# A change to a kernel

A Trainium2 kernel in raw Bass. Each change is traced through the code before it is run; then its result is given, and at the end why.

## The inputs

From the reference program:

~~~python
kernel_name = 'mk_recurrent_d2_jaxref_r8_d9c046'
~~~

The reference program's inputs, by name, type and shape:

~~~text
L0_attn_x: float32 [4, 1024, 128]
L0_attn_Wq: float32 [128, 128]
L0_attn_bq: float32 [128]
L0_attn_Wk: float32 [128, 128]
L0_attn_bk: float32 [128]
L0_attn_Wv: float32 [128, 128]
L0_attn_bv: float32 [128]
L0_attn_Wo: float32 [128, 128]
L0_attn_bo: float32 [128]
L0_attn_rel_table: float32 [255, 8]
L0_ffn_gate_w: float32 [128, 8]
L0_ffn_gate_b: float32 [8]
L0_ffn_expert_w: float32 [8, 128, 128]
L0_ffn_expert_b: float32 [8, 128]
L1_attn_Wq: float32 [128, 128]
L1_attn_Wk: float32 [128, 128]
L1_attn_Wv: float32 [128, 128]
L1_attn_Wo: float32 [128, 128]
L1_attn_lq1: float32 [8]
L1_attn_lk1: float32 [8]
L1_attn_lq2: float32 [8]
L1_attn_lk2: float32 [8]
L1_ffn_router_w: float32 [8, 128]
L1_ffn_w1: float32 [8, 256, 128]
L1_ffn_b1: float32 [8, 256]
L1_ffn_w2: float32 [8, 128, 256]
L1_ffn_b2: float32 [8, 128]
~~~

## The kernel

This version passes the check below. Parts that the changes do not touch are left out, as marked.

~~~python
import concourse.bass as bass
from concourse import mybir
from collections import namedtuple
from contextlib import ExitStack
import numpy as np
F32 = mybir.dt.float32
BF16 = mybir.dt.bfloat16
ALU = mybir.AluOpType
ACT = mybir.ActivationFunctionType
AX = mybir.AxisListType
P = 128
B, S, D = 4, 1024, 128
T = B * S
GROUP = 512
GT = GROUP // P
GROUPS = T // GROUP
H = 16
DH = 8
PAIRS = H // 2
NB = S // P
# ... lines 21 to 23 left out
ROWS = SLOTS * DH
# ... lines 25 to 27 left out
CH = 4
HALF = P // 2
CQ = HALF // CH
# ... lines 31 to 34 left out
LAMBDA_INIT = 0.8 - 0.6 * float(np.exp(-0.3 * 6))
EPS = 1e-5
SCALE = float(DH) ** -0.5
BIG = 1e30
CLAMP = 1e18
UNITS = 2 * NB
MR_, XR = 3, 3
ER = 2
QR = 3
AHEAD = 2 * NB
def position_table_rows(rel):
    y = np.arange(YW)
    out = [rel[np.clip(HALF * a + MAXLEN - 1 - (y - Y0), 0, 2 * MAXLEN - 2)].T for a in range(2) for _ in range(SLOTS)]
    return np.concatenate(out, 0)
Step = namedtuple("Step", "kind u jb part n need first last", defaults=(None,) * 6)
def block_order(layer, u):
    k = u % NB
    return k if layer == 0 else (NB - 1 - k // 2 if k % 2 == 0 else k // 2)
# ... lines 53 to 118 stand in the diff
        ring = {"max": "max", "maxt": "max", "near": "act", "mb": "act", "exp": "act", "nsub": "nsub", "nexp": "nexp"}.get(it.kind)
        if ring:
            it = it._replace(n=count[ring])
            count[ring] += 1
            made[it.kind, it.u, it.jb, it.part] = it.n
        if it.kind == "exp":
# ... lines 125 to 127 left out
            it = it._replace(need=made["far", it.u, it.jb])
        elif it.kind == "nmax":
            it = it._replace(need=made["near", it.u, it.jb, it.part])
        elif it.kind == "nsub":
            it = it._replace(need=made["mb", it.u, None, 3])
        elif it.kind == "nexp":
            it = it._replace(need=made["nsub", it.u, it.jb, it.part])
        elif it.kind == "av":
            near = is_near(layer, block_order(layer, it.u), it.jb)
            it = it._replace(need=made["nexp", it.u, it.jb, CH - 1] if near else made["exp", it.u, it.jb, it.part],
                             n=None if near else made["far", it.u, it.jb])
        elif it.kind == "ocopy" and layer == 1:
            it = it._replace(need=made["far", it.u, block_order(layer, it.u)])
        plan.append(it)
    return plan, count
def build(nc, ins, out):
    ctx = ExitStack()
    with ctx:
        def sb(name, shape, dt=F32):
            return ctx.enter_context(nc.sbuf_tensor(name, shape, dt))
        def sem(name):
            return ctx.enter_context(nc.semaphore(name))
        def dram(name, shape, dt=F32):
            return nc.dram_tensor(name, shape, dt, kind="Internal").ap()
# ... lines 152 to 158 stand in the diff
        rel_t = sb("rel_t", [KD, YW], BF16)
        col = sb("col", [P, 5])
        bk2 = sb("bk2", [P, 2])
        bv = sb("bv", [P, D])
        bo = sb("bo", [1, D])
        ones_row = sb("ones_row", [1, P])
        add3 = sb("add3", [KM, P], BF16)
        gate_b = sb("gate_b", [P, E])
        lam_in = sb("lam_in", [P, 4, DH])
        lam_w = sb("lam_w", [P, 2, DH])
        lam_s = sb("lam_s", [P, 4])
        w = {}
        for n in ("q", "k", "v", "o"):
            for layer in range(2):
# ... lines 173 to 179 stand in the diff
        VV = sb("VV", [P, 2, NB, 168])
        newton = sb("newton", [P, 8])
        x_mid = dram("x_mid", (T, D))
        g_dram = dram("g_dram", (T, D))
        qk_dram = dram("qk_dram", (3, B, 3, D, S), BF16)
        v_dram = [dram("v_dram0", (T, H * (DH + 1))), dram("v_dram1", (T, PAIRS * (2 * DH + 1)))]
        weights_in = sem("weights_in")
        waited = sem("waited")
        sp_waited = sem("sp_waited")
        setup_done = sem("setup_done")
        lam_exp = sem("lam_exp")
        lam_sum = sem("lam_sum")
# ... lines 192 to 197 stand in the diff
        rel_p2 = setup_sb("rel_p2", [KD, YW], BF16)
        loads = [
            (eye[:, :], ins["eye"]), (mask_f[:, :, :], ins["mask"]), (rank[:, :, :], ins["rank"]),
            (levels[:, :], ins["levels"]), (rel_f[:, :], ins["rel"]), (col[:, 0:4], ins["cols"]),
# ... lines 202 to 206 left out
        with nc.Block() as block:
            @block.sync
            def _(sp):
                for dst, src in loads:
                    sp.dma_start(dst, src).then_inc(weights_in, 16)
            @block.gpsimd
            def _(pool):
                pool.memset(QS[:, :, :, :, :], 0.0)
                pool.memset(QP[:, :, :, :], 0.0)
                pool.memset(KS[:, :, :, :, :], 1.0)
                pool.memset(ones_row[:, :], 1.0)
                pool.memset(add3[0:KD, :], 0.0)
# ... lines 219 to 226 stand in the diff
            def _(dve):
                dve.wait_ge(weights_in, LOADED)
                dve.tensor_copy(eye_b[:, :], eye[:, :])
                dve.tensor_copy(mask_b[:, :, :], mask_f[:, :, :])
# ... lines 231 to 249 left out
            def _(act):
# ... lines 251 to 254 left out
        def rsqrt(dve, y, v, n):
# ... lines 256 to 260 left out
            for _ in range(3):
# ... lines 262 to 264 left out
                dve.tensor_tensor(t, t, v, ALU.mult)
                dve.drain()
                dve.scalar_tensor_tensor(y, t, 1.5, y, ALU.add, ALU.mult)
            dve.drain()
# ... lines 269 to 274 stand in the diff
            stats = local("stats", [P, GT, 6])
            mv = local("mv", [P, GT, 2])
            var = local("var", [P, GT])
            rstd = local("rstd", [P, GT])
            XN = local("XN", [P, GT, P])
            XT = local("XT", [P, 2, GROUP])
# ... lines 281 to 286 stand in the diff
            OH = local("OH", [P, 2, GT, E])
            MX = local("MX", [P, 4, GT])
            C = local("C", [P, 2, GT, E])
            odds = local("odds", [P, GT])
# ... lines 291 to 296 left out
            x_in, x_free = sem(n + "x_in"), sem(n + "x_free")
            xn_ready, xt_psum, xt_ready = sem(n + "xn_ready"), sem(n + "xt_psum"), sem(n + "xt_ready")
            proj_psum, proj_used = sem(n + "proj_psum"), sem(n + "proj_used")
            f_ready, p1_ready, r_ready, p2_ready = (sem(n + s) for s in ("f_ready", "p1_ready", "r_ready", "p2_ready"))
            parts_ready, v_ready, qk_stored, v_stored = (sem(n + s) for s in ("parts_ready", "v_ready", "qk_stored", "v_stored"))
            logits_psum, c_ready, ct_psum, ct_ready, bias_psum, bias_used = (
                sem(n + s) for s in ("logits_psum", "c_ready", "ct_psum", "ct_ready", "bias_psum", "bias_used"))
            diff_ready, odds_ready = sem(n + "diff_ready"), sem(n + "odds_ready")
            hid_psum, hid_ready = sem(n + "hid_psum"), sem(n + "hid_ready")
            y_psum, y_used = sem(n + "y_psum"), sem(n + "y_used")
            acc_ready, ge_ready, g_ready, g_stored = (sem(n + s) for s in ("acc_ready", "ge_ready", "g_ready", "g_stored"))
            expert_in = sem(n + "expert_in")
            if layer == 0:
                exp_w = local("exp_w", [P, E, P])
                expert_loads = [(exp_w[:, :, :], ins["expert_w"])]
            else:
                w1 = local("w1", [P, E, FF])
                b1 = local("b1", [P, E, 2])
# ... lines 315 to 321 stand in the diff
            def steps(body, g, p, experts=True, front=True, gate=True):
                for e in range(E):
                    if experts:
                        body("expert", g, p, e)
# ... lines 326 to 329 left out
            def run(eng, body):
                steps(body, -1, 1, experts=False, gate=False)
                steps(body, 0, 0, gate=False)
                with eng.Fori(0, GROUPS // 2 - 1) as pair:
                    steps(body, 2 * pair + 1, 1)
                    steps(body, 2 * pair + 2, 0)
                steps(body, GROUPS - 1, 1, front=False)
                body("gate", GROUPS - 1, 1, None)
            with nc.Block() as block:
# ... lines 339 to 344 stand in the diff
                                           ALU.subtract).then_inc(r_ready, 1)
                        pool.wait_ge(p2_ready, f + 1)
                        pool.tensor_tensor(PARTS[:, 2, 0:streams, :], FR[:, 0:streams, :], PARTS[:, 1, 0:streams, :],
                                           ALU.subtract).then_inc(parts_ready, 1)
# ... lines 349 to 352 left out
                        parts(f)
                    parts(GROUPS - 1)
                @block.sync
# ... lines 356 to 362 stand in the diff
                        for s in range(streams):
                            sp.dma_start(qk_dram[s][b][:, :, span].rearrange("r f s -> f r s"), PARTS[:, :, s, :]).then_inc(qk_stored, 16)
                    def store_gate(f):
                        sp.wait_ge(g_ready, f + 1)
# ... lines 367 to 372 stand in the diff
                    with sp.Fori(1, B) as b:
                        for c in range(2):
                            store_v(2 * b + c)
# ... lines 376 to 379 left out
                    sp.wait_ge(v_stored, 16 * GROUPS + 1)
                    sp.wait_ge(qk_stored, 16 * streams * GROUPS + 1)
                    sp.wait_ge(g_stored, 16 * GROUPS + 1)
                @block.scalar
                def _(act):
                    if layer == 0:
                        act.wait_ge(setup_done, 2)
                    def body(kind, f, p, k):
                        if kind == "expert" and layer == 1:
                            if k == 0 and type(f) is int and f == 0:
                                act.wait_ge(expert_in, 16 * len(expert_loads))
                            for h in range(2):
                                act.wait_ge(hid_psum, f * 2 * E + 2 * k + h + 1)
                                act.activation(HM[:, k % 2, h, :], bank[:, HB + h, :], ACT.Gelu,
# ... lines 394 to 397 left out
                        if kind == "front" and k == 1:
                            act.wait_ge(xt_psum, f + 1)
                            act.activation(XT[:, p, :], bank[:, SMALL, :], ACT.Copy).then_inc(xt_ready, 1)
# ... lines 401 to 407 left out
                        if kind == "front" and k == 6:
                            act.wait_ge(ct_psum, f + 1)
                            act.activation(CT[:, :], bank[0:E, SMALL, :], ACT.Copy).then_inc(ct_ready, 1)
# ... lines 411 to 415 left out
                def _(pe):
# ... lines 417 to 421 left out
                    def hidden(g, p, e):
                        for h in range(2):
                            pe.wait_ge(hid_ready, g * 2 * E + 2 * e + h + 1)
                            pe.matmul(bank[:, HB + h, :], w1[:, e, h * P:(h + 1) * P], XT[:, p, :],
                                      start=True, stop=True).then_inc(hid_psum, 1)
                    def body(kind, f, p, k):
                        if kind == "expert":
                            if k == 0 and type(f) is int and f == 0:
                                pe.wait_ge(expert_in, 16 * len(expert_loads))
                            if layer == 1:
# ... lines 432 to 435 left out
                                elif not (type(f) is int and f == GROUPS - 1):
# ... lines 437 to 469 left out
                        if kind == "front" and k == 6:
                            pe.wait_ge(c_ready, f + 1)
                            for t in range(GT):
                                last = pe.transpose(bank[0:E, SMALL, t * P:(t + 1) * P], C[:, p, t, :], eye[:, :])
                            last.then_inc(ct_psum, 1)
                        if kind == "front" and k == 7:
                            pe.wait_ge(ct_ready, f + 1)
                            for t in range(GT):
                                last = pe.matmul(bank[:, SMALL, t * P:(t + 1) * P], CT[:, t * P:(t + 1) * P],
# ... lines 479 to 482 left out
                def _(dve):
# ... lines 484 to 488 left out
                    dve.sem_inc(v_stored, 1)
                    dve.sem_inc(g_stored, 1)
                    def spread(a):
                        return a[:, :, None].broadcast_to([P, GT, E])
                    def pick(scores, best, one_hot):
                        dve.tensor_reduce(best, scores, AX.X, ALU.max)
                        dve.drain()
                        dve.tensor_tensor(SEL[:, :, :], scores, spread(best), ALU.is_equal)
# ... lines 497 to 501 left out
                        dve.tensor_tensor(one_hot, SEL[:, :, :], spread(MX[:, 3, :]), ALU.is_equal)
# ... lines 503 to 520 left out
                    def take_projections(f):
                        for s in range(streams):
                            dve.wait_ge(proj_psum, 3 * f + min(s, 1) + 1)
                            src = bank[:, QB + min(s, 1), :]
# ... lines 525 to 532 left out
                        dve.drain()
                        dve.sem_inc(f_ready, 1)
                        dve.wait_ge(proj_psum, 3 * f + 3)
                        dve.wait_ge(v_stored, 16 * f + 1)
# ... lines 537 to 546 stand in the diff
                    def route(f, p):
                        dve.wait_ge(logits_psum, f + 1)
                        lp = bank[:, SMALL, 0:GT * E].rearrange("p (t e) -> p t e", e=E)
                        if layer == 0:
# ... lines 551 to 563 left out
                    def router_weights(f, p):
# ... lines 565 to 570 left out
                        dve.tensor_tensor(LG[:, :, :], OH[:, 0, :, :], spread(MX[:, 1, :]), ALU.mult)
                        dve.drain()
                        dve.tensor_tensor(L2[:, :, :], OH[:, 1, :, :], spread(MX[:, 2, :]), ALU.mult)
                        dve.drain()
                        dve.tensor_tensor(C[:, p, :, :], LG[:, :, :], L2[:, :, :], ALU.add).then_inc(c_ready, 1)
                    def body(kind, f, p, k):
                        if kind == "expert":
                            dve.drain()
                            dve.wait_ge(y_psum, f * E + k + 1)
                            for t in range(GT):
                                last = dve.scalar_tensor_tensor(ACC[:, p, t, :], bank[:, YB + k % 2, t * P:(t + 1) * P],
# ... lines 582 to 602 left out
                        if kind == "front" and k == 7:
                            dve.wait_ge(bias_psum, f + 1)
                            dve.tensor_copy(ACC[:, p, :, :], bank[:, SMALL, :].rearrange("p (t d) -> p t d", t=GT))\
                               .then_inc(bias_used, 1)
                    run(dve, body)
        def attention_stage(layer, x_src, dst, stage):
            plan, count = attention_plan(layer)
            NMAX, NACT, NFAR, NSUB, NNEXP = (count[k] for k in ("max", "act", "far", "nsub", "nexp"))
            n = f"a{layer}_"
            def local(name, shape, dt=F32):
                return stage.enter_context(nc.sbuf_tensor(f"{n}{name}", shape, dt))
# ... lines 614 to 619 stand in the diff
            MP = local("MP", [H, 2, 3, P], BF16)
            MR = local("MR", [H, P])
            OS = local("OS", [P, 512])
            RC = local("RC", [P, H])
            ON = local("ON", [P, H, 2 * DH])
            OD = local("OD", [P, PAIRS, 2 * DH])
            OQ = local("OQ", [P, PAIRS, 2 * DH])
            SS = local("SS", [P, PAIRS])
            RS = local("RS", [P, PAIRS])
# ... lines 629 to 633 left out
            kv_in = [sem(n + f"kv_in{i}") for i in range(2)]
            q_in = [sem(n + f"q_in{i}") for i in range(QR)]
            m_in = [sem(n + f"m_in{i}") for i in range(QR)]
            max_psum, max_used = sem(n + "max_psum"), sem(n + "max_used")
            pm_ready = sem(n + "pm_ready")
            m_ready, m_psum, m_split = sem(n + "m_ready"), sem(n + "m_psum"), sem(n + "m_split")
            act_psum, act_done, av_done = sem(n + "act_psum"), sem(n + "act_done"), sem(n + "av_done")
            nsub_done, nexp_done, av_last = sem(n + "nsub_done"), sem(n + "nexp_done"), sem(n + "av_last")
            o_copied, ob_psum, o_normed, ot_psum, ot_ready, s_psum = (
                sem(n + s) for s in ("o_copied", "ob_psum", "o_normed", "ot_psum", "ot_ready", "s_psum"))
            misc_used = sem(n + "misc_used")
            xg_in = [sem(n + f"xg_in{i}") for i in range(2)]
            final_done = sem(n + "final_done")
            stored = [sem(n + f"stored{i}") for i in range(2)]
            VD = DH * (1 + layer)
            VH = H if layer == 0 else PAIRS
# ... lines 650 to 652 left out
            RING = [len(range(i, UNITS, QR)) for i in range(QR)]
            PAIRS_OF_BATCHES = B // 2
            x_v = x_src.rearrange("(c u p) d -> c u p d", u=UNITS, p=P)
            g_v = g_dram.rearrange("(c u p) d -> c u p d", u=UNITS, p=P)
            d_v = dst.rearrange("(c u p) d -> c u p d", u=UNITS, p=P)
            v_v = v_dram[layer].rearrange("(c b j p) d -> c b p j d", b=2, j=NB, p=P)
            qk_v = qk_dram.rearrange("s (c b) r (h d) i -> s c b r h d i", b=2, d=DH)
            SB, AV, MISC = MR_, 6, 7
            def ring_wait(eng, count, per_pair, c, k, ring, before):
                eng.wait_ge(count, c * per_pair + max(k - ring + 1, 0) + before)
            def block_of(u):
                return block_order(layer, u)
            def near(u, jb):
                return is_near(layer, block_of(u), jb)
            def near_buffer(u, jb):
                return SN[:, u % 2, jb - block_of(u) + 1, :, :]
            def chunk_of(a, part):
                return a.rearrange("p h (a c q) -> p h a c q", a=2, c=CH)[:, :, :, part, :]
            def as_near(a):
                return a.rearrange("p (h a q) -> p h a q", h=H, a=2)
            def kblock(rows, u, jb, pair):
                side = 1 if layer == 0 and jb > block_of(u) + 1 else 0
                return KS[0:rows, u // NB, side, pair, jb * P:(jb + 1) * P]
            def near_scores(pe, dst_bank, rows, u, jb, c):
                q = u % QR
                view = dst_bank.rearrange("p (h a q) -> p h a q", h=H, a=2)
                for pair in range(PAIRS):
# ... lines 680 to 700 left out
            with nc.Block() as block:
                @block.sync
                def _(sp):
                    def load_q(c, u):
                        r, i0 = u % QR, block_of(u) * P
                        ring_wait(sp, o_copied, UNITS, c, u, QR, AHEAD)
                        sp.sem_inc(sp_waited, 1)
                        for s0, ns, part in QRUNS:
                            src = qk_v[0, c, u // NB, part].rearrange("(p h) d i -> h d p i", h=2)
                            for s in range(s0, s0 + ns):
                                for hh in range(2):
                                    row = hh * ROWS + s * DH
                                    sp.dma_start(QS[row:row + DH, r, :, hh, :], src[hh][:, :, i0:i0 + P]).then_inc(q_in[r], 16)
# ... lines 714 to 720 left out
                    def load_kv(c, lb):
                        sp.wait_ge(o_copied, c * UNITS + NB * lb + AHEAD - NB)
                        for v in range(2 - layer):
                            for s in range(SLOTS):
                                for hh in range(2):
                                    row = hh * ROWS + s * DH
                                    src = qk_v[1 + v, c, lb, KPART[s]].rearrange("(p h) d i -> h d p i", h=2)[hh]
                                    sp.dma_start(KS[row:row + DH, lb, v, :, :], src).then_inc(kv_in[lb], 16)
                        sp.dma_start(VV[:, lb, :, 0:VH * (VD + 1)], v_v[c][lb]).then_inc(kv_in[lb], 16)
                    with sp.Fori(0, PAIRS_OF_BATCHES) as c:
# ... lines 731 to 734 left out
                        for it in plan:
                            u = it.u
                            if it.kind == "msplit":
                                sp.wait_ge(m_split, c * UNITS + u + 1)
# ... lines 739 to 746 left out
                            if it.kind == "final":
                                sp.wait_ge(final_done, c * UNITS + u + 1 + 2)
                                sp.sem_inc(sp_waited, 1)
                                sp.dma_start(d_v[c][u // NB * NB + block_of(u)], XO[:, u % 2, :]).then_inc(stored[u % 2], 16)
                    for r in range(2):
                        sp.wait_ge(stored[r], 16 * B * NB // 2 + 1)
                @block.gpsimd
                def _(pool):
                    def load_xg(c, u):
                        r, row = u % 2, u // NB * NB + block_of(u)
                        pool.wait_ge(final_done, c * UNITS + u + 1)
# ... lines 758 to 760 left out
                    with pool.Fori(0, PAIRS_OF_BATCHES) as c:
                        load_xg(c, 0)
                        load_xg(c, 1)
                        for it in plan:
                            if it.kind == "nsub":
                                pool.wait_ge(act_done, c * NACT + it.need + 1 + XR)
                                sn = as_near(near_buffer(it.u, it.jb)[:, it.part, :])
                                pool.tensor_tensor(sn, sn, chunk_of(MB[:, :, :], it.part), ALU.add).then_inc(nsub_done, 1)
# ... lines 769 to 771 left out
                def _(act):
                    with act.Fori(0, PAIRS_OF_BATCHES) as c:
                        for it in plan:
                            kind, u, jb, part = it.kind, it.u, it.jb, it.part
                            if kind in ("near", "mb", "exp"):
                                act.wait_ge(act_psum, c * NACT + it.n + 1)
                                src = bank[:, SB + it.n % XR, :]
                            if kind == "near":
                                act.activation(near_buffer(u, jb)[:, part, :], src, ACT.Copy).then_inc(act_done, 1)
                            elif kind == "mb":
                                act.activation(MB[:, 4 * part:4 * part + 4, :].rearrange("p h i -> p (h i)"), src, ACT.Copy)\
                                   .then_inc(act_done, 1)
                            elif kind == "exp":
                                if part == 0:
                                    ring_wait(act, av_done, NFAR, c, it.need, ER, ER)
                                act.activation(EX[:, it.need % ER, part * 512:(part + 1) * 512], src, ACT.Exp, scale=SCALE)\
                                   .then_inc(act_done, 1)
                            elif kind == "nexp":
                                act.wait_ge(nsub_done, c * NSUB + it.need + 1)
                                sn = near_buffer(u, jb)[:, part, :]
                                act.activation(sn, sn, ACT.Exp, scale=SCALE).then_inc(nexp_done, 1)
                            elif kind == "ocopy":
                                if layer == 0:
                                    act.wait_ge(av_last, c * UNITS + u + 1)
                                else:
                                    act.wait_ge(av_done, c * NFAR + it.need + 1 + ER)
                                act.activation(OS[:, :], bank[:, AV, :], ACT.Copy).then_inc(o_copied, 1)
                            elif kind == "oturned":
                                act.wait_ge(ot_psum, c * UNITS + u + 1)
                                act.activation(OT[:, :], bank[:, MISC, 0:P], ACT.Copy).then_inc(ot_ready, 1)
                @block.tensor
                def _(pe):
                    with pe.Fori(0, PAIRS_OF_BATCHES) as c:
                        misc = [0]
                        seen = None
                        def misc_bank():
                            pe.wait_ge(misc_used, c * 3 * UNITS + misc[0] + 1)
                            misc[0] += 1
                        for it in plan:
                            kind, u, jb, part = it.kind, it.u, it.jb, it.part
                            r = u % QR
                            if kind in ("max", "near") and seen != u:
                                seen = u
                                pe.wait_ge(q_in[r], QD * (RING[r] * c + u // QR + 1))
                                if u % NB == 0:
                                    pe.wait_ge(kv_in[u // NB], KVD * (c + 1))
                            if kind in ("max", "maxt"):
                                ring_wait(pe, max_used, NMAX, c, it.n, MR_, MR_)
                                mb = bank[:, it.n % MR_, :]
                            if kind in ("near", "mb", "exp"):
                                ring_wait(pe, act_done, NACT, c, it.n, XR, XR)
                                eb = bank[:, SB + it.n % XR, :]
                            if kind == "max" and layer == 0:
                                far_scores(pe, mb, KD, u, jb, part).then_inc(max_psum, 1)
                            elif kind == "near":
                                near_scores(pe, eb, KD, u, jb, part).then_inc(act_psum, 1)
                            elif kind == "max":
                                h0, heads = part
                                j0, j1 = jb * 512, min((jb + 1) * 512, (block_of(u) + 1) * P)
                                width, diagonal = j1 - j0, j1 == (block_of(u) + 1) * P
                                for k in range(heads):
                                    h = h0 + k
                                    last = pe.matmul(mb[:, k * width:(k + 1) * width], QS[0:KD, r, h // 2, h % 2, :],
                                                     KS[0:KD, u // NB, 0, h // 2, j0:j1], start=k == 0,
                                                     stop=not diagonal, skip_group_check=True)
                                if diagonal:
                                    out_m = mb[:, 0:heads * width].rearrange("p (h j) -> p h j", h=heads)
                                    last = pe.matmul(out_m[:, :, width - P:width], eye_b[:, :],
                                                     mask_b[:, 0:1, :].broadcast_to([P, heads, P]),
                                                     start=False, stop=True, skip_group_check=True)
                                last.then_inc(max_psum, 1)
                            elif kind == "maxt":
                                pe.wait_ge(pm_ready, c * UNITS + u + 1)
                                for k in range(4):
                                    last = pe.transpose(mb[:, k * P:(k + 1) * P], PM[:, 4 * part + k, :], eye[:, :])
                                last.then_inc(max_psum, 1)
                            elif kind == "mrow":
                                misc_bank()
                                pe.wait_ge(m_ready, c * UNITS + u + 1)
                                pe.transpose(bank[0:H, MISC, 0:P], M[:, :], eye[:, :]).then_inc(m_psum, 1)
                            elif kind == "mb":
                                if part == 0:
                                    pe.wait_ge(m_in[r], 48 * (RING[r] * c + u // QR + 1))
                                for k in range(2):
                                    last = pe.matmul(eb[:, k * 2 * P:(k + 1) * 2 * P], add3[:, :],
                                                     QS[0:KM, r, 2 * part + k, :, :].rearrange("k h i -> k (h i)"),
                                                     start=True, stop=True)
                                last.then_inc(act_psum, 1)
                            elif kind == "exp":
# ... lines 861 to 863 left out
                            elif kind == "av":
                                if near(u, jb):
                                    if part == 0:
                                        pe.wait_ge(nexp_done, c * NNEXP + it.need + 1)
                                else:
                                    pe.wait_ge(act_done, c * NACT + it.need + 1 + XR)
                                if it.first and part == 0:
                                    pe.wait_ge(o_copied, c * UNITS + u + AHEAD)
                                for k in range(4):
                                    h = 4 * part + k
                                    dst_o = bank[32 * k:32 * k + 32, AV, part * P:(part + 1) * P]
                                    vo = (h if layer == 0 else h // 2) * (VD + 1)
                                    if near(u, jb):
                                        ex = near_buffer(u, jb).rearrange("p c (h a q) -> p h a c q", h=H, a=2)[:, h]
                                        dst_o = dst_o.rearrange("p (a c q) -> p a c q", a=2, c=CH)
                                    else:
                                        ex = EX[:, it.n % ER, h * P:(h + 1) * P]
                                    last = pe.matmul(dst_o, VV[:, u // NB, jb, vo:vo + 32], ex,
                                                     start=bool(it.first) and part == 0, stop=bool(it.last),
                                                     skip_group_check=True)
                                if part == CH - 1 and not near(u, jb):
                                    last.then_inc(av_done, 1)
                                elif part == CH - 1 and it.last:
                                    last.then_inc(av_last, 1)
                            elif kind == "oback":
                                misc_bank()
                                pe.wait_ge(o_copied, c * UNITS + u + 1 + AHEAD)
                                for k in range(4):
                                    last = pe.transpose(bank[:, MISC, k * P:(k + 1) * P], OS[:, k * P:(k + 1) * P], eye[:, :])
                                last.then_inc(ob_psum, 1)
                            elif kind == "oturn":
                                misc_bank()
                                pe.wait_ge(o_normed, c * UNITS + u + 1)
                                pe.transpose(bank[:, MISC, 0:P], OF[:, :], eye[:, :]).then_inc(ot_psum, 1)
                            elif kind == "oproj":
                                pe.wait_ge(ot_ready, c * UNITS + u + 1)
                                last = pe.matmul(bank[:, MISC, P:2 * P], OT[:, :], w["o", layer][:, :],
                                                 start=True, stop=layer == 1)
                                if layer == 0:
                                    last = pe.matmul(bank[:, MISC, P:2 * P], ones_row[:, :], bo[:, :], start=False, stop=True)
                                last.then_inc(s_psum, 1)
                @block.vector
                def _(dve):
                    dve.sem_inc(max_used, MR_)
                    dve.sem_inc(act_done, XR)
# ... lines 909 to 914 left out
                    with dve.Fori(0, PAIRS_OF_BATCHES) as c:
                        for it in plan:
                            kind, u, jb, part = it.kind, it.u, it.jb, it.part
# ... lines 918 to 938 stand in the diff
                                                  AX.X, ALU.max).then_inc(max_used, 1)
                                if part == 3:
                                    dve.drain()
                                    dve.sem_inc(m_ready, 1)
                            elif kind == "max":
                                (h0, heads), ib = part, block_of(u)
                                width = min((jb + 1) * 512, (ib + 1) * P) - jb * 512
                                two = ib >= 4
                                target = M2[:, h0:h0 + heads, jb] if two else M[:, h0:h0 + heads]
                                dve.tensor_reduce(target, mb[:, 0:heads * width].rearrange("p (h j) -> p h j", h=heads),
                                                  AX.X, ALU.max).then_inc(max_used, 1)
                                if h0 + heads == H and jb == ib // 4:
                                    dve.drain()
                                    if two:
                                        dve.tensor_tensor(M[:, :], M2[:, :, 0], M2[:, :, 1], ALU.max)
                                        dve.drain()
                                    dve.sem_inc(m_ready, 1)
                            elif kind == "msplit":
                                mp = MP[:, u % 2, :, :]
                                mt = bank[0:H, MISC, 0:P]
                                dve.wait_ge(m_psum, c * UNITS + u + 1)
# ... lines 960 to 967 left out
                            elif kind == "onorm":
                                o = bank[:, MISC, :].rearrange("p (h d) -> p h d", d=32)
                                dve.wait_ge(ob_psum, c * UNITS + u + 1)
                                dve.reciprocal(RC[:, :], o[:, :, VD])
                                dve.drain()
                                if layer == 0:
                                    dve.tensor_tensor(OF[:, :].rearrange("p (h d) -> p h d", d=VD), o[:, :, 0:VD],
                                                      RC[:, :, None].broadcast_to([P, H, VD]), ALU.mult)\
# ... lines 976 to 978 left out
                                else:
                                    odd = RC[:, :].rearrange("p (a two) -> p a two", two=2)[:, :, 1]
                                    dve.tensor_scalar(odd, odd, neg_lam, None, ALU.mult)
                                    dve.drain()
                                    dve.tensor_tensor(ON[:, :, :], o[:, :, 0:VD], RC[:, :, None].broadcast_to([P, H, VD]),
                                                      ALU.mult).then_inc(misc_used, 1)
                                    dve.drain()
                                    both = ON[:, :, :].rearrange("p (a two) d -> p a two d", two=2)
# ... lines 987 to 992 left out
                                    dve.tensor_scalar(SS[:, :], SS[:, :], 1.0 / VD, EPS, ALU.mult, ALU.add)
                                    dve.drain()
                                    rsqrt(dve, RS[:, :], SS[:, :], PAIRS)
                                    dve.tensor_scalar(RS[:, :], RS[:, :], 1.0 - LAMBDA_INIT, None, ALU.mult)
                                    dve.drain()
                                    dve.tensor_tensor(OF[:, :].rearrange("p (h d) -> p h d", d=VD), OD[:, :, :],
                                                      RS[:, :, None].broadcast_to([P, PAIRS, VD]), ALU.mult)\
                                       .then_inc(o_normed, 1)
                            elif kind == "final":
                                r = u % 2
                                dve.wait_ge(s_psum, c * UNITS + u + 1)
                                dve.wait_ge(xg_in[r], 32 * (c * NB + u // 2) + 32)
                                dve.tensor_tensor(TM[:, :], bank[:, MISC, P:2 * P], XG[:, r, 1, :], ALU.mult)\
                                   .then_inc(misc_used, 1)
                                dve.drain()
                                dve.wait_ge(stored[r], 16 * (c * NB + u // 2) + 1)
                                dve.tensor_tensor(XO[:, r, :], TM[:, :], XG[:, r, 0, :], ALU.add).then_inc(final_done, 1)
        xf = ins["x"]
        for layer, (src, dst) in enumerate(((xf, x_mid), (x_mid, out))):
# ... lines 1012 to 1056 left out
~~~

## The check

Each version is built for the chip and then run in the instruction-level simulator with its race detector on. The run must end, and the outputs must be finite and agree with the reference within bounds. A version can fail by a data race, a semaphore race, a deadlock, NaN or inf, wrong values, a read of memory that it has not written, or a refusal by the build. The simulator fills memory that was never written with NaN and refuses most reads of bytes that still belong to an earlier tile.

## Change 1, to the kernel above

~~~diff
--- before.py
+++ after.py
@@ -53,66 +53,43 @@
 def is_near(layer, ib, jb):
     return layer == 0 and abs(ib - jb) <= 1
 def attention_plan(layer):
-    raw = []
-    for s in range(UNITS + 2):
-        items = []
-        if s < UNITS:
-            ib, m = block_order(layer, s), []
-            if layer == 0:
-                nears = [jb for jb in range(NB) if is_near(layer, ib, jb)]
-                fars = [jb for jb in range(NB) if not is_near(layer, ib, jb)]
-                for k, jb in enumerate(fars):
-                    m += [Step("max", s, jb, c, first=k == 0) for c in range(CH)]
-                    if 0 < k <= len(nears):
-                        m += [Step("nmax", s, nears[k - 1], c) for c in range(CH)]
-                    if k < len(nears):
-                        m += [Step("near", s, nears[k], c) for c in range(CH)]
-                m[-1] = m[-1]._replace(last=True)
-                m += [Step("maxt", s, None, c) for c in range(H // 4)]
-            else:
-                if ib >= 4:
-                    m += [Step("max", s, 0, (h, 1)) for h in range(H)]
-                heads = max(1, 4 // (ib % 4 + 1))
-                m += [Step("max", s, ib // 4, (h, heads)) for h in range(0, H, heads)]
-            weight = {"near": 1.5, "nmax": 0.4}
-            total, at = sum(weight.get(it.kind, 1.0) for it in m), 0.0
-            for it in m:
-                at += weight.get(it.kind, 1.0)
-                items.append((at / total * 0.82, it))
-            items.append((0.86, Step("mrow", s)))
-            items.append((0.87, Step("msplit", s)))
-        if 1 <= s <= UNITS:
-            u = s - 1
-            ib = block_order(layer, u)
-            jbs = [jb for jb in range(NB if layer == 0 else ib + 1) if not is_near(layer, ib, jb)]
-            nears = [jb for jb in range(NB) if is_near(layer, ib, jb)]
-            m = []
-            for k, jb in enumerate(jbs):
-                for c in range(CH):
-                    m.append(Step("exp", u, jb, c))
-                    if k:
-                        m.append(Step("av", u, jbs[k - 1], c, first=k == 1, last=k == len(jbs) and not nears))
-            m += [Step("av", u, jbs[-1], c, first=len(jbs) == 1, last=not nears) for c in range(CH)]
-            begin, end = (0.1, 0.6) if layer == 0 else (0.0, 1.0)
-            for k, it in enumerate(m):
-                items.append((begin + (k + 0.5) / len(m) * (end - begin), it))
-            if layer == 0:
-                items += [(0.02 * c, Step("mb", u, None, c)) for c in range(4)]
-                items += [(0.1 + 0.01 * k, Step("nsub", u, jb, c))
-                          for k, (jb, c) in enumerate((jb, c) for jb in nears for c in range(CH))]
-                m = []
-                for k in range(len(nears) + 1):
-                    if k < len(nears):
-                        m += [Step("nexp", u, nears[k], c) for c in range(CH)]
-                    if k:
-                        m += [Step("av", u, nears[k - 1], c, first=False, last=k == len(nears)) for c in range(CH)]
-                items += [(0.62 + 0.36 * (k + 0.5) / len(m), it) for k, it in enumerate(m)]
-        if s >= 2:
-            for at, kind in ((0.08, "ocopy"), (0.14, "oback"), (0.2, "onorm"), (0.4, "oturn"), (0.45, "oturned"),
-                             (0.55, "oproj"), (0.6, "final")):
-                items.append((at, Step(kind, s - 2)))
-        items.sort(key=lambda x: x[0])
-        raw += [it for _, it in items]
+    timed = []
+    def spread(begin, end, steps):
+        timed.extend((begin + (k + 0.5) / len(steps) * (end - begin), step) for k, step in enumerate(steps))
+    for u in range(UNITS):
+        ib = block_order(layer, u)
+        keys = NB if layer == 0 else ib + 1
+        fars = [jb for jb in range(keys) if not is_near(layer, ib, jb)]
+        nears = [jb for jb in range(keys) if is_near(layer, ib, jb)]
+        if layer == 0:
+            spread(u, u + 0.86, [Step("max", u, jb, c, first=jb == fars[0]) for jb in fars for c in range(CH)])
+            spread(u + 0.14, u + 0.86, [Step("near", u, jb, c) for jb in nears for c in range(CH)])
+            spread(u + 0.14 + 0.72 / len(nears) + 0.05, u + 0.91,
+                   [Step("nmax", u, jb, c, first=jb == nears[1]) for jb in nears[1:] for c in range(CH)])
+            spread(u + 0.92, u + 0.93, [Step("merge", u, None, c) for c in range(CH)])
+            spread(u + 0.95, u + 0.99, [Step("maxt", u, None, c) for c in range(H // 4)])
+            at = {"mrow": 1.01, "msplit": 1.03, "mb": 1.11, "begin": 1.13, "end": 2.09, "ocopy": 2.1, "oback": 2.17,
+                  "onorm": 2.2, "oturn": 2.3, "oturned": 2.33, "oproj": 2.38, "final": 2.42}
+            spread(u + at["mb"], u + at["mb"] + 0.04, [Step("mb", u, None, c) for c in range(4)])
+            spread(u + 1.16, u + 1.46, [Step("nsub", u, jb, c) for jb in nears for c in range(CH)])
+        else:
+            m = [Step("max", u, 0, (h, 1)) for h in range(H)] if ib >= 4 else []
+            heads = max(1, 4 // (ib % 4 + 1))
+            m += [Step("max", u, ib // 4, (h, heads)) for h in range(0, H, heads)]
+            spread(u, u + 0.92, m)
+            at = {"mrow": 1.05, "msplit": 1.1, "begin": 1.35, "end": 2.31, "ocopy": 2.33, "oback": 2.4,
+                  "onorm": 2.5, "oturn": 2.8, "oturned": 2.85, "oproj": 2.95, "final": 3.0}
+        m, order = [], fars + nears
+        for k in range(len(order) + 1):
+            for c in range(CH):
+                if k < len(order):
+                    m.append(Step("nexp" if order[k] in nears else "exp", u, order[k], c))
+                if k:
+                    m.append(Step("av", u, order[k - 1], c, first=k == 1, last=k == len(order)))
+        spread(u + at["begin"], u + at["end"], m)
+        timed += [(u + at[kind], Step(kind, u)) for kind in
+                  ("mrow", "msplit", "ocopy", "oback", "onorm", "oturn", "oturned", "oproj", "final")]
+    raw = [step for _, step in sorted(timed, key=lambda x: x[0])]
     count = {"max": 0, "act": 0, "nsub": 0, "nexp": 0, "far": 0, "av": 0}
     made, plan = {}, []
     for it in raw:
@@ -152,7 +129,6 @@
         bank = ctx.enter_context(nc.psum_tensor("bank", [P, 8, 512], F32))
         eye = sb("eye", [P, P])
         eye_b = sb("eye_b", [P, P], BF16)
-        mask_f = sb("mask_f", [P, 2, P])
         mask_b = sb("mask_b", [P, 2, P], BF16)
         rank = sb("rank", [P, GT, E])
         levels = sb("levels", [KD, 2])
@@ -173,7 +149,6 @@
                 w[n, layer] = sb(f"w{n}{layer}", [P, P])
         gate_w = [sb("gate_w0", [P, E]), sb("gate_w1", [P, E])]
         out_b = [sb("out_b0", [E, P]), sb("out_b1", [E, P])]
-        VA = [sb("VA0", [P, GT, H, DH + 1]), sb("VA1", [P, GT, PAIRS, 2 * DH + 1])]
         KS = sb("KS", [P, 2, 2, PAIRS, S], BF16)
         QS = sb("QS", [P, QR, PAIRS, 2, P], BF16)
         QP = sb("QP", [KD, QR, H, P], BF16)
@@ -192,6 +167,7 @@
         setup = ctx.enter_context(ExitStack())
         def setup_sb(name, shape, dt=F32):
             return setup.enter_context(nc.sbuf_tensor(name, shape, dt))
+        mask_f = setup_sb("mask_f", [P, 2, P])
         rel_f = setup_sb("rel_f", [KD, YW])
         rel_r = setup_sb("rel_r", [KD, YW])
         rel_p = setup_sb("rel_p", [KD, YW], BF16)
@@ -219,8 +195,6 @@
                 pool.drain()
                 pool.memset(add3[KD:KM, :], 1.0)
                 pool.drain()
-                pool.memset(VA[0][:, :, :, :], 1.0)
-                pool.memset(VA[1][:, :, :, :], 1.0)
                 pool.memset(VV[:, :, :, :], 0.0).then_inc(setup_done, 1)
                 pool.drain()
             @block.vector
@@ -269,6 +243,8 @@
         def token_stage(layer, x_src, stage):
             n = f"t{layer}_"
             streams = 3 if layer == 0 else 2
+            HV, VD = (H, DH) if layer == 0 else (PAIRS, 2 * DH)
+            v_ones = sem(n + "v_ones")
             def local(name, shape, dt=F32):
                 return stage.enter_context(nc.sbuf_tensor(f"{n}{name}", shape, dt))
             X = local("X", [P, GT, P])
@@ -281,6 +257,7 @@
             FQ = local("FQ", [P, 3, GROUP])
             FR = local("FR", [P, 3, GROUP])
             PARTS = local("PARTS", [P, 3, 3, GROUP], BF16)
+            VA = local("VA", [P, GT, HV, VD + 1])
             LG = local("LG", [P, GT, E])
             L2 = local("L2", [P, GT, E])
             SEL = local("SEL", [P, GT, E])
@@ -315,7 +292,6 @@
                 w2 = local("w2", [P, E, 2, P])
                 expert_loads = [(w1[:, :, :], ins["w1"]), (b1[:, :, :], ins["b1"]), (w2[:, :, :, :], ins["w2"])]
             SMALL, QB, KB, VB, HB, YB = 0, 1, 2, 3, 4, 6
-            vw = VA[layer]
             x_v = x_src.rearrange("(g t p) d -> g p t d", t=GT, p=P)
             g_v = g_dram.rearrange("(g t p) d -> g p t d", t=GT, p=P)
             v_v = v_dram[layer].rearrange("(g t p) d -> g p t d", t=GT, p=P)
@@ -339,6 +315,7 @@
                 @block.gpsimd
                 def _(pool):
                     pool.dma_start(X[:, :, :], x_v[0]).then_inc(x_in, 16)
+                    pool.memset(VA[:, :, :, VD:VD + 1], 1.0).then_inc(v_ones, 1)
                     def parts(f):
                         pool.wait_ge(p1_ready, f + 1)
                         pool.tensor_tensor(FR[:, 0:streams, :], FQ[:, 0:streams, :], PARTS[:, 0, 0:streams, :],
@@ -356,7 +333,7 @@
                 def _(sp):
                     def store_v(f):
                         sp.wait_ge(v_ready, f + 1)
-                        sp.dma_start(v_v[f], vw[:, :, :, :].rearrange("p t h d -> p t (h d)")).then_inc(v_stored, 16)
+                        sp.dma_start(v_v[f], VA[:, :, :, :].rearrange("p t h d -> p t (h d)")).then_inc(v_stored, 16)
                     def store_qk(b, c):
                         f, span = 2 * b + c, slice(c * GROUP, (c + 1) * GROUP)
                         sp.wait_ge(parts_ready, f + 1)
@@ -367,6 +344,7 @@
                         sp.dma_start(g_v[f], G[:, :, :]).then_inc(g_stored, 16)
                     for to, src in expert_loads:
                         sp.dma_start(to, src).then_inc(expert_in, 16)
+                    sp.wait_ge(v_ones, 1)
                     for c in range(2):
                         store_v(c)
                         store_qk(0, c)
@@ -537,10 +515,10 @@
                         vp = bank[:, VB, :].rearrange("p (t h d) -> p t h d", t=GT, d=DH * (1 + layer))
                         if layer == 0:
                             for t in range(GT):
-                                last = dve.tensor_tensor(vw[:, t, :, 0:DH], vp[:, t],
+                                last = dve.tensor_tensor(VA[:, t, :, 0:DH], vp[:, t],
                                                          bv[:, :].rearrange("p (h d) -> p h d", d=DH), ALU.add)
                         else:
-                            last = dve.tensor_copy(vw[:, :, :, 0:2 * DH], vp)
+                            last = dve.tensor_copy(VA[:, :, :, 0:2 * DH], vp)
                         last.then_inc(proj_used, 1)
                         dve.drain()
                         dve.sem_inc(v_ready, 1)
@@ -614,6 +592,7 @@
             EX = local("EX", [P, ER, H * P])
             SN = local("SN", [P, 2, 3, CH, 512])
             MB = local("MB", [P, H, P])
+            PN = local("PN", [P, CH, 512])
             PM = local("PM", [P, H, P])
             M2 = local("M2", [P, H, 2])
             M = local("M", [P, H])
@@ -918,21 +897,25 @@
                             if kind in ("max", "maxt"):
                                 dve.wait_ge(max_psum, c * NMAX + it.n + 1)
                                 mb = bank[:, it.n % MR_, :]
-                            if kind in ("max", "nmax") and layer == 0:
-                                if kind == "max":
-                                    pm = PM[:, 4 * part:4 * part + 4, :].rearrange("p h i -> p (h i)")
-                                    if it.first:
-                                        last = dve.tensor_copy(pm, mb)
-                                    else:
-                                        last = dve.tensor_tensor(pm, mb, pm, ALU.max)
-                                    last.then_inc(max_used, 1)
+                            if kind == "max" and layer == 0:
+                                pm = PM[:, 4 * part:4 * part + 4, :].rearrange("p h i -> p (h i)")
+                                if it.first:
+                                    dve.tensor_copy(pm, mb).then_inc(max_used, 1)
                                 else:
-                                    dve.wait_ge(act_done, c * NACT + it.need + 1 + XR)
-                                    pm = chunk_of(PM[:, :, :], part)
-                                    last = dve.tensor_tensor(pm, as_near(near_buffer(u, jb)[:, part, :]), pm, ALU.max)
+                                    dve.tensor_tensor(pm, mb, pm, ALU.max).then_inc(max_used, 1)
                                 if part == CH - 1:
                                     dve.drain()
-                                if it.last:
+                            elif kind == "nmax":
+                                dve.wait_ge(act_done, c * NACT + it.need + 1 + XR)
+                                before = near_buffer(u, jb - 1)[:, part, :] if it.first else PN[:, part, :]
+                                dve.tensor_tensor(PN[:, part, :], near_buffer(u, jb)[:, part, :], before, ALU.max)
+                                if part == CH - 1:
+                                    dve.drain()
+                            elif kind == "merge":
+                                pm = chunk_of(PM[:, :, :], part)
+                                dve.tensor_tensor(pm, as_near(PN[:, part, :]), pm, ALU.max)
+                                if part == CH - 1:
+                                    dve.drain()
                                     dve.sem_inc(pm_ready, 1)
                             elif kind == "maxt":
                                 dve.tensor_reduce(M[:, 4 * part:4 * part + 4], mb.rearrange("p (h j) -> p h j", h=4),
~~~

### Trace

1. Hunks in order.
 - `attention_plan`: items are placed on one time axis by `spread`. New kind "merge"; "nmax" covers only `nears[1:]`; new times for mrow, msplit, mb and the output chain.
 - `mask_f`: from persistent to `setup_sb`.
 - `VA[0]`, `VA[1]` and their memsets go. A local `VA` [P, GT, HV, VD+1] arrives with `v_ones`, a Pool memset of the last column and an SP wait. `vw` is renamed in the store and in the DVE writes.
 - `PN` [P, 4, 512] fp32 is added to the attention stage.
 - DVE: nmax now folds into PN, merge folds PN into PM, and `pm_ready` moves to merge.

2. Space. PN adds 8192 bytes per partition. The removals give back 2304 + 2176 (VA) and 1024 (mask_f), so the attention stage grows by 2688. The large tensors (KS 64 KiB, SN 48, EX 16, QS 12, QP 12, VV 10.5, three of 8) already make about 186 KiB, and the small ones add some 20. `YW` and several allocations are left out, so the total cannot be formed. A refusal stays a minor possibility.

3. VA. Does anything read its ones column before it is written? The memset covers `VD:VD + 1` and increments `v_ones`; SP executes `sp.wait_ge(v_ones, 1)` before its first `store_v`. DVE writes only `0:DH` or `0:2 * DH`, columns disjoint from the memset. Stores wait on `v_ready`, and rewrites on `dve.wait_ge(v_stored, 16 * f + 1)`. No gap there.

4. mask_f. Its printed reader is the setup copy `dve.tensor_copy(mask_b[:, :, :], mask_f[:, :, :])`, and attention uses `mask_b`. Nothing printed reads it later.

5. Layer 0 nmax. Is `made["near", ...]` filled before use? With three nears, near jb1 part c stands at 0.41+0.06c and nmax at 0.46+0.06c; the last pair is 0.83 and 0.88. With two nears: 0.545+0.09c against 0.595+0.09c. The wait on near (jb, part) also covers jb-1, since ACT is FIFO and nears are consecutive. PN written for nears[1] is read for nears[2] only after the drain at part 3. Merge at 0.92 follows the last max (below 0.86) and the last nmax (below 0.91), both drained at part 3, and drains again before `pm_ready`. All operands are SBUF fp32 starting at partition 0, legal for VectorE.

6. PM and SN reuse. DVE's first copy for u+1 waits on a `max_psum` issued by PE after maxt u, and the Trainium skill's TensorE page says matmuls complete in program order. SN: av of u ends at u+2.09, while near of u+2 starts after u+2.14 on PE, and ACT waits for that `act_psum`. Pool's in-place nsub comes after mb part 3, which depends on msplit, behind the DVE nmax reads. MB: mb of u+1 at u+2.115 follows nexp u on ACT, and nexp waited for every nsub of u. These hold.

7. Layer 0 exp/av. mb parts stand at 1.115 to 1.145, and exp starts after 1.13, so mb part 0 with its `m_in` wait precedes it. nsub ends by 1.46; the first nexp, at index 36 of 64 for five fars, is near 1.68. Each av follows the four exps or nexps of its block. Unit u's av ends at 2.09, ocopy is at 2.1, and unit u+1 exp begins at u+2.13, so AV and EX turn over in order.

8. MISC bank. Can an oback fall between mrow and msplit, where PE could wait for ever? Fractions in layer 0: mrow .01, msplit .03, oback .17, onorm .2, oturn .3, final .42. Layer 1: final .0, mrow .05, msplit .1, oback .4, onorm .5, oturn .8, oproj .95. The uses do not interleave. The triggers of `load_q` are left out; ocopy of u precedes max of u+3 in both layers.

9. mrow has moved from before the next unit's max (old 0.86) to u+1.01 or u+1.05. Who writes M meanwhile? In layer 0 M is written by maxt at u+1.95 or later, gated by a PE transpose after mrow. In layer 1 M is written directly by max: `target = M2[...] if two else M[:, h0:h0 + heads]`, with `two = ib >= 4`.

10. Layer 1 block order for u = 0..7: 7, 0, 6, 1, 5, 2, 4, 3. Odd units write M directly.
 - Unit 1, ib 0, heads 4, four steps: first at 1.115, after mrow(0) at 1.05.
 - Unit 3, ib 1, heads 2, eight steps: first at 3.0575, just after mrow(2) at 3.05.
 - Unit 5, ib 2, heads 1, sixteen steps: first at 5 + 0.5/16·0.92 = 5.02875. mrow(4) is at 5.05, so this max is first.
 - Unit 7, ib 3, also sixteen steps: first at 7.02875, ahead of mrow(6) at 7.05.

11. Follow unit 5. PE issues max(5, h0=0), incrementing `max_psum`, and only later mrow(4): `misc_bank()`, `pe.wait_ge(m_ready, ... + 4 + 1)`, `pe.transpose(bank[0:H, MISC, 0:P], M[:, :], eye[:, :])`. DVE has raised `m_ready` for unit 4, ran final(2) at 5.0, and now reaches max(5, 0). It waits only for `max_psum` and runs `tensor_reduce` into `M[:, 0:1]`. `m_psum`, which would show that the transpose had finished, is waited on only in msplit(4) at 5.1. `misc_used` for mrow comes from final(2), before this reduce. Is there another order? The ring wait on `max_used` makes PE's later max steps wait for DVE, but the next max is at 5.08625, after mrow. Thus neither direction is ordered: PE reads M column 0 for unit 4 while DVE overwrites it for unit 5. The same happens at units 7, 13 and 15.

12. Would values show it? M is a softmax offset per row, so a wrong head-0 value may largely cancel; the race detector needs only the unordered pair.

13. Forecast: the unordered read and write of M in layer 1 lies on every schedule and should be reported as a data race. No deadlock or unwritten read was found. A space refusal is possible but unproved, and ranks below.

Verdict before the run: it fails with a data race (chance of passing: 8 in 100).

### Result

The version failed with a data race.

~~~text
RaceCondition: Single-core race (core 0)
WRITE(a1_M) without proper synchronization with prior op READ(a1_M) which is PE instruction #18141, but this WRITE is only synchronized with PE instructions through #18136.
Prior Instruction I-27140 :  PE Matmult wait:S[a1_m_ready]>=R[PE_tmp_27137] out=[dt.float32@bank_set+3584:[[4096, 16], [1, 128]]] in=[dt.float32@eye_set:[[128, 128], [1, 128]], dt.float32@a1_M_set:[[16, 128], [1, 16]]] start_tensor_calc=True stop_tensor_calc=True is_transpose=True tile_size=(128, 32) tile_position=(0, 0)  update:S[a1_m_psum]++1
Current Instruction I-31375 : DVE TensorReduce wait:S[a1_max_psum]>=R[DVE_tmp_31372] out=[dt.float32@a1_M_set:[[16, 128], [1, 1]]] in=[dt.float32@bank_set+512:[[4096, 128], [384, 1], [1, 384]]] op=AluOpType.max axis=AxisListType.X  update:S[a1_max_used]++1
~~~

## Trying a fix

Step 11 found it. READ of `a1_M` by PE #18141 is mrow(4)'s transpose; the unordered `TensorReduce` is max(5, h0=0): width 384 means ib 2, the output is column 0, and n = 100 gives `bank_set+512`. PE #18136 precedes the transpose.

~~~diff
--- before.py
+++ after.py
@@ -78,5 +78,5 @@
             m += [Step("max", u, ib // 4, (h, heads)) for h in range(0, H, heads)]
             spread(u, u + 0.92, m)
-            at = {"mrow": 1.05, "msplit": 1.1, "begin": 1.35, "end": 2.31, "ocopy": 2.33, "oback": 2.4,
+            at = {"mrow": 1.02, "msplit": 1.1, "begin": 1.35, "end": 2.31, "ocopy": 2.33, "oback": 2.4,
                   "onorm": 2.5, "oturn": 2.8, "oturned": 2.85, "oproj": 2.95, "final": 3.0}
         m, order = [], fars + nears
~~~

At 1.02, mrow(u) precedes the earliest direct M write of the next unit, at 1.02875, so that max's `max_psum` covers the transpose. Earlier steps of units with ib >= 4 write M2 only. The MISC turn still follows final(u-2) at 1.0, so no wait cycle arises, and no space is added. The risk is a fault that this race hid later in layer 1 or at the loop's turn. Chance of passing: 87 in 100.

The patched version passed the check.

The pass confirms that issuing mrow on PE before the first max whose result DVE writes directly to M closes the race; the patched version was not run on a chip. It cures the fault: every such max then follows the transpose on PE. Given up are 0.03 of mrow's delay and part of the slack after the unit's last max; the margin to 1.02875 is thin. A `dve.wait_ge` on `m_psum` before direct writes of M is another place to mend, not run.

## Why change 1 failed

The deciding rule comes from the message: a write must be ordered after the earlier read. In the passing kernel, mrow at 0.86 and msplit at 0.87 stood ahead of the next slot, so DVE had passed `m_psum` before the next unit's first max. The Trainium skill's architecture page calls unsynced access by independent engines a real hazard. On a chip the transpose could therefore read the next unit's value.

The trace in hindsight. The forecast was right, and steps 10 and 11 decided it. The run of the patched version bears them out: moving mrow alone was enough to pass. The race report closes the doubt of step 2, since this version was built and run and no refusal for space occurred. Step 2 and the `load_q` remark in step 8 rested on left-out lines. Step 12, that a wrong offset may largely cancel, is a guess that no run tests. Units 7, 13 and 15 share the pattern by the same arithmetic; the message does not reach them.

To carry over. When a schedule change moves a buffer's reader past the start of the next unit, compute both positions for each unit size, and check that the next write is ordered after that read, for instance by a wait on a semaphore raised by or after it, or that it goes to another slot.
